# A change to a kernel

A Trainium2 kernel in raw Bass. Each change is traced through the code before it is run; then its result is given, and at the end why.

## The inputs

From the reference program:

~~~python
kernel_name = 'mk_perceiver_d2_seqx_r4_5978d6'
~~~

The reference program's inputs, by name, type and shape:

~~~text
x: float32 [2, 256, 256]
ctx_1024: float32 [2, 4096, 256]
fside_1x1xSxS2_0: float32 [1, 1, 256, 4096]
L0_xattn_Wq: float32 [256, 512]
L0_xattn_Wk: float32 [256, 512]
L0_xattn_Wv: float32 [256, 512]
L0_xattn_Wo: float32 [512, 256]
L0_xattn_bo: float32 [256]
L0_attn_Wq: float32 [256, 256]
L0_attn_Wk: float32 [256, 256]
L0_attn_Wv: float32 [256, 256]
L0_attn_Wb: float32 [256, 4]
L0_attn_Wgamma: float32 [256, 4]
L0_attn_rot_logit: float32 [4]
L0_attn_conv_q: float32 [256, 4]
L0_attn_conv_k: float32 [256, 4]
L0_attn_conv_v: float32 [256, 4]
L0_attn_o_norm_w: float32 [64]
L0_attn_Wo: float32 [256, 256]
L0_attn_frac_conv_w: float32 [4, 256, 2]
L0_attn_frac_gate_w: float32 [256, 1]
L0_attn_frac_gate_b: float32 [1]
L0_attn_mixer_norm_w: float32 [256]
L0_ffn_router_W: float32 [256, 15]
L0_ffn_router_b: float32 [15]
L0_ffn_sW1: float32 [256, 256]
L0_ffn_sb1: float32 [256]
L0_ffn_sW2: float32 [256, 256]
L0_ffn_sb2: float32 [256]
L0_ffn_eW1: float32 [15, 256, 256]
L0_ffn_eb1: float32 [15, 256]
L0_ffn_eW2: float32 [15, 256, 256]
L0_ffn_eb2: float32 [15, 256]
L1_xattn_Wq: float32 [1024, 256]
L1_xattn_Wk: float32 [1024, 256]
L1_xattn_Wv: float32 [1024, 256]
L1_xattn_Wp: float32 [256, 1024]
L1_attn_wq: float32 [256, 256]
L1_attn_bq: float32 [256]
L1_attn_wk: float32 [256, 256]
L1_attn_bk: float32 [256]
L1_attn_wv: float32 [256, 256]
L1_attn_bv: float32 [256]
L1_attn_wo: float32 [256, 256]
L1_attn_bo: float32 [256]
L1_ffn_wf: float32 [256, 256]
L1_ffn_uf: float32 [256, 256]
L1_ffn_bf: float32 [256]
L1_ffn_wi: float32 [256, 256]
L1_ffn_ui: float32 [256, 256]
L1_ffn_bi: float32 [256]
L1_ffn_wc: float32 [256, 256]
L1_ffn_uc: float32 [256, 256]
L1_ffn_bc: float32 [256]
L1_ffn_wo: float32 [256, 256]
L1_ffn_uo: float32 [256, 256]
L1_ffn_bo: float32 [256]
L1_ffn_in_c: float32 [256]
~~~

## The kernel

This version passes the check below. Parts that the changes do not touch are left out, as marked.

~~~python
from contextlib import ExitStack
import numpy as np
import concourse.bass as bass
from concourse import mybir
F32 = mybir.dt.float32
F32R = mybir.dt.float32r
I32 = mybir.dt.int32
ALU = mybir.AluOpType
ACT = mybir.ActivationFunctionType
AX = mybir.AxisListType
P = 128
FREE = 1
B, S, D, S2 = 2, 256, 256, 4096
T = B * S // P
DC = D // P
LN_EPS = 1e-5
class Core:
    def __init__(self, nc, stack):
# ... lines 19 to 23 left out
        self.ident = self.sb("ident", [P, P])
# ... lines 25 to 43 left out
def start(nc, c, a):
    cleared = c.sem("ident_cleared")
    with nc.Block() as block:
# ... lines 47 to 57 left out
        def _(pool):
            pool.memset(c.ident[:, :], 0.0).then_inc(cleared, 1)
            pool.wait_ge(cleared, 1)
            pool.affine_select(out=c.ident[:, :], in_=c.ident[:, :], compare_op=ALU.not_equal, fill=1.0,
# ... lines 62 to 83 left out
def norm_tensor(c, pe, k, bank=0):
    for t in range(T):
        pe.wait_ge(c.ln_rows, T * k + t + 1)
        for j in range(DC):
            last = pe.transpose(c.ps[:, bank + j, t * P:(t + 1) * P], c.XN[:, t, j * P:(j + 1) * P], c.ident[:, :])
# ... lines 89 to 101 left out
def cross_attention(nc, c, k, tag, wqkv, w_out, b_out, ctx_t, biased, heads, scale):
# ... lines 103 to 117 left out
    with ExitStack() as stack:
# ... lines 119 to 168 left out
        with nc.Block() as block:
# ... lines 170 to 207 left out
            def _(pe):
# ... lines 209 to 273 left out
                def turn(m, head, g):
# ... lines 275 to 278 left out
                    for kt in range(2):
                        for qt in range(2):
                            at = (2 * g + kt) * P
                            last = pe.transpose(c.ps[:, 4 + g % AHEAD, kt * S + qt * P:kt * S + (qt + 1) * P],
                                                E[:, qt, at:at + P], c.ident[:, :])
# ... lines 284 to 594 left out
def delta_rule(nc, c, k, a):
    H, HD, M = 4, 64, T * 4
    NCH = S // CH
    with ExitStack() as stack:
# ... lines 599 to 616 left out
        F = sb("fractal", [P, DC, T * P])
# ... lines 618 to 649 left out
        small_done, gates_done, gamma_rows, gamma_mean = (sem("small_done"), sem("gates_done"),
# ... lines 651 to 653 left out
        fractal_done, fractal_turned, fractal_kept = sem("fractal_done"), sem("fractal_turned"), sem("fractal_kept")
        frac_root, frac_scaled = sem("frac_root"), sem("frac_scaled")
        norm_sums, norm_roots = sem("norm_sums"), sem("norm_roots")
        q_ready, k_ready, v_ready = sem("q_ready"), sem("k_ready"), sem("v_ready")
        turned, turned_kept = sem("turned"), sem("turned_kept")
        grams, grams_kept = sem("grams"), sem("grams_kept")
        p_done, p_kept, x_done, x_kept = sem("p_done"), sem("p_kept"), sem("x_done"), sem("x_kept")
        uw_done, uw_kept = sem("uw_done"), sem("uw_kept")
        ws_done, ut_done, o_done, o_kept, ku_done, state_done = (
            sem("ws_done"), sem("ut_done"), sem("o_done"), sem("o_kept"), sem("ku_done"), sem("state_done"))
        o_sums, o_roots, o_ready, o_turned, o_turned_kept, core_done = (
            sem("o_sums"), sem("o_roots"), sem("o_ready"), sem("o_turned"), sem("o_turned_kept"), sem("core_done"))
        dve_step, pool_step, act_step = sem("dve_step"), sem("pool_step"), sem("act_step")
        def bank2(n):
            return c.ps[:, n:n + 2, :].rearrange("p a n -> p (a n)")
        def heads(v, n=HD):
            return v.rearrange("p (m d) -> p m d", d=n)
        def lane(h):
            return slice((h % 2) * HD, (h % 2) * HD + HD)
        def gram(kind, t, h):
            at = h // 2 * P
            return c.ps[:, 2 + 2 * kind + h % 2, at:at + P]
        def grams_of(kind, t):
            return c.ps[:, 2 + 2 * kind:4 + 2 * kind, 0:2 * P].rearrange(
                "p a (u n) -> p u a n", n=P)
        def step_at(n, b, h):
            at = (n % 2) * 2 * B * HD + (2 * b + h // 2) * HD
            return slice(at, at + HD)
        def step_of(bank, row, n, b):
            at = (n % 2) * 2 * B * HD + 2 * b * HD
            return c.ps[row, bank:bank + 2, at:at + 2 * HD].rearrange("p a (u d) -> p u a d", d=HD)
        def by_parity(v):
            return v.rearrange("p (u a) d -> p u a d", a=2)
        with nc.Block() as block:
            @block.sync
            def _(sync):
                for i, (to, what) in enumerate([
                    (W[:, :, :, :], a["delta_w"]), (CW[:, :, :, :], a["delta_conv"]), (W9[:, :, :], a["delta_w9"]),
                    (ANG[:, :, :, :], a["delta_angles"]), (MASK[:, :, :], a["delta_masks"]),
                    (ROWS[:, :, :], a["delta_rows"]), (FW[:, :, :, :], a["delta_frac"]),
                    (WO[:, :, :], a["L0_attn_Wo"].rearrange("(j p) n -> p j n", p=P)),
                    (MIX[:, :], a["L0_attn_rot_logit"].partition_broadcast(P)),
                    (GB[:, :], a["L0_attn_frac_gate_b"].partition_broadcast(P)),
                    (ONW[:, :], a["L0_attn_o_norm_w"].partition_broadcast(P)),
                    (MNW[:, :], a["L0_attn_mixer_norm_w"].partition_broadcast(P)),
                ]):
                    sync.dma_start(to, what).then_inc(w_in if i < 2 else loads, 16)
            @block.tensor
            def _(pe):
                norm_tensor(c, pe, k)
                pe.wait_ge(c.ln_ready, k + 1)
                pe.wait_ge(w_in, 16 * 2)
                for s in range(3):
                    for j in range(DC):
                        for i in range(DC):
                            last = pe.matmul(c.ps[:, 2 + 2 * s + j, :], W[:, s, i, j * P:(j + 1) * P],
                                             c.XNT[:, i, :], start=(i == 0), stop=(i == DC - 1))
                    last.then_inc(lin_done, 1)
                pe.wait_ge(loads, 16 * 10)
                for t in range(T):
                    for i in range(DC):
                        last = pe.matmul(c.ps[:, 0, t * 16:t * 16 + 9], c.XNT[:, i, t * P:(t + 1) * P],
                                         W9[:, i, :], start=(i == 0), stop=(i == DC - 1))
                last.then_inc(small_done, 1)
                for s in range(3):
                    pe.wait_ge(silu_done, s + 1)
                    for t in range(T):
                        for j in range(DC):
                            last = pe.transpose(bank2(2 + 2 * s)[:, t * D + j * P:t * D + (j + 1) * P],
                                                Y[:, s, j, t * P:(t + 1) * P], c.ident[:, :])
                    last.then_inc(rows_done, 1)
                pe.wait_ge(gamma_rows, T)
                pe.matmul(c.ps[:, 1, 0:M * 4], c.ones[:, :], GM[:, :, :, :].rearrange("p t c h -> p (t c h)"),
                          start=True, stop=True).then_inc(gamma_mean, 1)
                pe.wait_ge(v_ready, M)
                for s, (rows, ready) in enumerate([(Q, q_ready), (K, k_ready), (KB, k_ready)]):
                    pe.wait_ge(ready, max(s, 1))
                    for j in range(DC):
                        for t in range(T):
                            last = pe.transpose(c.ps[:, 2 + 2 * s + j, t * P:(t + 1) * P],
                                                rows[:, t * H + 2 * j:t * H + 2 * j + 2, :].rearrange("p m d -> p (m d)"),
                                                c.ident[:, :])
                    last.then_inc(turned, 1)
# ... lines 737 to 742 stand in the diff
                        for h in range(H):
                            last = pe.matmul(gram(kind, t, h),
# ... lines 745 to 757 stand in the diff
                        if T * lev + t >= 2:
                            pe.wait_ge(p_kept, T * lev + t - 1)
                        elif t < 2:
                            pe.wait_ge(grams_kept, 3 * T)
                        for h in range(H):
                            last = pe.matmul(c.ps[:, 2 + t % 2, h * P:(h + 1) * P], AT[:, t * H + h, :],
                                             X[:, t * H + h, :], start=True, stop=True)
                        last.then_inc(p_done, 1)
                    def join(t):
                        pe.wait_ge(p_kept, T * lev + t + 1)
                        if T * lev + t >= 2:
                            pe.wait_ge(x_kept, 2 * (T * lev + t - 1 + T))
                        for h in range(H if lev < 3 else 0):
                            pe.matmul(c.ps[:, 4 + t % 2, h * P:(h + 1) * P], XT[:, t * H + h, :],
                                      PR[:, t * H + h, :], start=True, stop=True)
                        for h in range(H):
                            last = pe.matmul(c.ps[:, 6 + t % 2, h * P:(h + 1) * P], PR[:, t * H + h, :],
                                             XT[:, t * H + h, :], start=True, stop=True)
                        last.then_inc(x_done, 1)
                    product(0)
                    for t in range(T):
                        if t + 1 < T:
                            product(t + 1)
                        join(t)
                pe.wait_ge(x_kept, 2 * T * 5)
                for m in range(M):
                    last = pe.matmul(bank2(2)[:, m * HD:(m + 1) * HD], XT[:, m, :], U[:, m, :],
                                     start=True, stop=True)
                last.then_inc(uw_done, 1)
                for h in range(H):
                    for t in range(T):
                        last = pe.matmul(c.ps[lane(h), 4 + h // 2, t * P:(t + 1) * P], KB[:, t * H + h, :],
                                         XT[:, t * H + h, :], start=True, stop=True)
                last.then_inc(uw_done, 1)
                pe.wait_ge(uw_kept, 2)
                for n in range(NCH):
                    row = slice(n % 4 * CH, n % 4 * CH + CH)
                    chains = [(b, h) for b in range(B) for h in range(H)]
                    def tile(b):
                        return 2 * b + n // 4
                    def tok(b):
                        return slice(tile(b) * P + n % 4 * CH, tile(b) * P + n % 4 * CH + CH)
                    def state(b, h):
                        return ST[lane(h), 2 * b + h // 2, :]
                    if n >= 1:
                        pe.wait_ge(state_done, n)
                        if n >= 3:
                            pe.wait_ge(ut_done, B * (n - 2))
                        for b, h in chains:
                            last = pe.matmul(c.ps[row, 2 + h % 2, step_at(n, b, h)], WT[lane(h), h // 2, tok(b)],
                                             state(b, h), start=True, stop=True)
                        last.then_inc(ws_done, 1)
                    if n >= 2:
                        pe.wait_ge(o_kept, B * (n - 1))
                    if n >= 1:
                        for b, h in chains:
                            pe.matmul(c.ps[row, 4 + h % 2, step_at(n, b, h)], CT[lane(h), 0, h // 2, tok(b)],
                                      state(b, h), start=(b == 0 and h < 2), stop=False, skip_group_check=True)
                        pe.wait_ge(ut_done, B * n)
                    for b, h in chains:
                        at = (b * H + h) * HD
                        last = pe.matmul(c.ps[lane(h), 6 + n % 2, (2 * b + h // 2) * HD:(2 * b + h // 2 + 1) * HD],
                                         K[row, tile(b) * H + h, :], U[row, tile(b) * H + h, :],
                                         start=True, stop=True)
                    last.then_inc(ku_done, 1)
                    for b, h in chains:
                        m = tile(b) * H + h
                        last = pe.matmul(c.ps[row, 4 + h % 2, step_at(n, b, h)], AQ[row, m, row], U[row, m, :],
                                         start=(n == 0 and b == 0 and h < 2), stop=True, skip_group_check=True)
                    last.then_inc(o_done, 1)
                pe.wait_ge(o_ready, 1)
                pe.wait_ge(fractal_kept, 1)
                for j in range(DC):
                    for t in range(T):
                        last = pe.transpose(c.ps[:, j, t * P:(t + 1) * P],
                                            O[:, t * H + 2 * j:t * H + 2 * j + 2, :].rearrange("p m d -> p (m d)"),
                                            c.ident[:, :])
                last.then_inc(o_turned, 1)
                pe.wait_ge(o_turned_kept, 1)
                for t in range(T):
# ... lines 838 to 842 left out
            def _(act):
# ... lines 844 to 853 left out
                act.activation(G9[:, :, 0:8], c.ps[:, 0, 0:T * 16].rearrange("p (t n) -> p t n", n=16)[:, :, 0:8],
                               ACT.Sigmoid).then_inc(gates_done, 1)
                act.activation(G9[:, :, 8], c.ps[:, 0, 0:T * 16].rearrange("p (t n) -> p t n", n=16)[:, :, 8],
                               ACT.Sigmoid, bias=GB[:, 0:1]).then_inc(gates_done, 1)
# ... lines 858 to 861 left out
                act.wait_ge(gates_done, 2)
                for m in range(M):
                    act.activation(U[:, m, :], bank2(6)[:, m * HD:(m + 1) * HD], ACT.Copy,
# ... lines 865 to 871 left out
                act.wait_ge(fractal_turned, 1)
                for t in range(T):
                    act.activation(FR[:, t, :], bank2(0)[:, t * D:(t + 1) * D], ACT.Square,
# ... lines 875 to 878 left out
                act.activation(U[:, :, :].rearrange("p m d -> p (m d)"), bank2(2), ACT.Copy).then_inc(uw_kept, 1)
# ... lines 880 to 892 left out
            def _(pool):
# ... lines 894 to 899 left out
                for j in range(DC):
                    st.add(pool.tensor_scalar(F[:, j, :], c.XNT[:, j, :], FS[:, j:j + 1], None, ALU.mult))
                for i in range(4):
# ... lines 903 to 908 left out
                    for j in range(DC):
                        f = F[:, j, :].rearrange("p (b n) -> p b n", b=B)
# ... lines 911 to 914 left out
                        else:
                            ins.then_inc(fractal_done, 1)
                    st.after()
            @block.vector
            def _(dve):
# ... lines 920 to 952 left out
                dve.wait_ge(gates_done, 2)
# ... lines 954 to 957 left out
                for s, out in enumerate([Q, K]):
                    dve.wait_ge(rows_done, s + 1)
                    src = heads(bank2(2 + 2 * s))
# ... lines 961 to 986 left out
                for par in range(2):
                    half = slice(par * HD, par * HD + HD)
                    mean = c.ps[half, 1, 0:M * 4].rearrange("p (tc h) -> p tc h", h=H)
                    dve.tensor_copy(GS[half, :, :, :].rearrange("p t c h -> p (t c) h"),
                                    mean[:, :, par::2]).then_inc(gates_done, 1)
                dve.wait_ge(k_ready, 1)
                dve.wait_ge(gates_done, 4)
# ... lines 994 to 999 left out
                eye = c.ident[:, :].unsqueeze(1).to_broadcast([P, H, P])
# ... lines 1001 to 1033 left out
                for t in range(T):
                    ins = dve.scalar_tensor_tensor(out=FR[:, t, :], in0=bank2(0)[:, t * D:(t + 1) * D],
# ... lines 1036 to 1077 left out
def experts(nc, c, k, a):
    N, TOP = 15, 3
    E = N + 1
    with ExitStack() as stack:
# ... lines 1082 to 1091 left out
        TRI = sb("before", [P, N, N])
# ... lines 1093 to 1122 left out
        with nc.Block() as block:
# ... lines 1124 to 1180 left out
            def _(pe):
# ... lines 1182 to 1216 left out
                for t in range(T):
                    last = pe.transpose(c.ps[0:E, 0, t * P:(t + 1) * P], CW[:, t, :], c.ident[:, :])
# ... lines 1219 to 1304 left out
def quantised_attention(nc, c, k, a):
# ... lines 1306 to 1308 left out
    with ExitStack() as stack:
# ... lines 1310 to 1354 left out
        ident_done, products, scores = sem("ident"), sem("products"), sem("scores")
# ... lines 1356 to 1359 left out
        with nc.Block() as block:
# ... lines 1361 to 1367 left out
            def _(pool):
                pool.tensor_copy(IB[:, :], c.ident[:, :]).then_inc(ident_done, 1)
# ... lines 1370 to 1381 left out
            def _(pe):
                calls = [0]
                def gather(n):
# ... lines 1385 to 1387 left out
                    pe.transpose(c.ps[0:n, 0, 0:P], COL[:, 0:n], c.ident[:, :]).then_inc(turned, 1)
# ... lines 1389 to 1441 left out
                for t in range(T):
                    for j in range(DC):
                        last = pe.transpose(c.ps[:, 2 + t // 2, t % 2 * D + j * P:t % 2 * D + (j + 1) * P],
                                            OF[:, j, t * P:(t + 1) * P], c.ident[:, :])
                last.then_inc(o_turned, 1)
            @block.vector
            def _(dve):
# ... lines 1449 to 1451 left out
                def gather(n, at):
# ... lines 1453 to 1456 left out
                    dve.tensor_scalar(DG[0:n, 0:n], c.ident[0:n, 0:n], MR[0:n, 0:1], None, ALU.mult).then_inc(diag, 1)
# ... lines 1458 to 1618 left out
def recurrent(nc, c, k, a):
    FG, IG, CG, OG = range(4)
    with ExitStack() as stack:
# ... lines 1622 to 1629 left out
        F = sb("gates", [P, 3, DC, S])
# ... lines 1631 to 1637 left out
        with nc.Block() as block:
# ... lines 1639 to 1644 left out
            def _(pe):
# ... lines 1646 to 1677 left out
                for t in range(T):
                    for j in range(DC):
                        last = pe.transpose(c.ps[:, 2 + t, j * P:(j + 1) * P], H[:, j, t * P:(t + 1) * P], c.ident[:, :])
                    last.then_inc(o_turned, 1)
            @block.scalar
            def _(act):
                norm_scalar(c, act, k)
                act.wait_ge(loads, 16 * 3)
                for t in range(B):
                    for n, gate in enumerate((FG, IG, CG)):
                        act.wait_ge(sums, 3 * t + n + 1)
                        for j in range(DC):
                            act.activation(F[:, gate, j, :], c.ps[:, bank(gate, j), t * S:(t + 1) * S],
# ... lines 1691 to 1697 left out
            def _(dve):
# ... lines 1699 to 1704 left out
                for t in range(B):
                    dve.wait_ge(gates, 6 * t + 6)
                    dve.tensor_tensor(TM[:, :, :], F[:, IG, :, :], F[:, CG, :, :], ALU.mult).then_inc(kept, 1)
                    dve.tensor_tensor(C[:, :, :], F[:, FG, :, :], C[:, :, :], ALU.mult).then_inc(kept, 1)
# ... lines 1709 to 1792 left out
~~~

## The check

Each version is built for the chip and then run in the instruction-level simulator with its race detector on. The run must end, and the outputs must be finite and agree with the reference within bounds. A version can fail by a data race, a semaphore race, a deadlock, NaN or inf, wrong values, a read of memory that it has not written, or a refusal by the build. The simulator fills memory that was never written with NaN and refuses most reads of bytes that still belong to an earlier tile. The race detector takes semaphore waits and drains, with what follows from them, as order. Queue order serves between TensorE's matmuls and transposes, except in the row-tile case below; on another engine it does not order a compute instruction's write after an earlier compute instruction's read, whatever the distance. It also counts as data races, when nothing orders them, two engines on one PSUM bank and 32-partition quadrant, reads included; two matmuls from different row tiles of one tiling mode into one bank and quadrant; and two Pool instructions in which different Q7 cores both read or both write the same 16 partitions, the cores being counted from each operand's start partition. A wait on an engine's compute instruction covers its earlier compute instructions. Most reads of SBUF or PSUM bytes last written under another tensor's name are refused, padding included.

## Change 1, to the kernel above

~~~diff
--- before.py
+++ after.py
@@ -737,6 +737,14 @@
                 pe.wait_ge(turned_kept, 3)
                 for t in range(T):
                     tok = slice(t * P, (t + 1) * P)
+                    if t == 1:
+                        pe.wait_ge(fractal_done, DC)
+                        pe.wait_ge(gates_done, 4)
+                        for u in range(T):
+                            for j in range(DC):
+                                last = pe.transpose(bank2(0)[:, u * D + j * P:u * D + (j + 1) * P],
+                                                    F[:, j, u * P:(u + 1) * P], c.ident[:, :])
+                        last.then_inc(fractal_turned, 1)
                     for kind, (left, right) in enumerate([(1, 2), (2, 1), (1, 0)]):
                         if t >= 1:
                             pe.wait_ge(grams_kept, 3 * (t - 1) + kind + 1)
@@ -745,13 +753,6 @@
                                              CT[lane(h), left, h // 2, tok], CT[lane(h), right, h // 2, tok],
                                              start=True, stop=True)
                         last.then_inc(grams, 1)
-                pe.wait_ge(fractal_done, DC)
-                pe.wait_ge(gates_done, 4)
-                for t in range(T):
-                    for j in range(DC):
-                        last = pe.transpose(bank2(0)[:, t * D + j * P:t * D + (j + 1) * P],
-                                            F[:, j, t * P:(t + 1) * P], c.ident[:, :])
-                last.then_inc(fractal_turned, 1)
                 for lev in range(4):
                     def product(t):
                         pe.wait_ge(x_kept, 2 * (T * lev + t + 1))
~~~

### Trace

**Step 1. Hunks.**
- Hunk 1 adds, inside the gram loop at `t == 1`, the waits `fractal_done >= DC` and `gates_done >= 4`. It then adds eight transposes of `F` into `bank2(0)` (PSUM banks 0 and 1) and one increment of `fractal_turned`. The inner loop variables are `u` and `j`.
- Hunk 2 removes the same waits, transposes and increment from after the gram loop, before `for lev in range(4)`.
- No buffer, semaphore or shape is new.

**Step 2. Loop variables and indices.** Could the inserted loop disturb the gram loop? `tok` is a slice computed from `t` before the insertion, and the insertion iterates over `u`, so `t` stays 1 and `tok` stays 128:256. `j` is not read by the gram body. `last` is reassigned by `last = pe.matmul(gram(kind, t, h), ...` before `last.then_inc(grams, 1)`. T = 2*256//128 = 4, so `t == 1` is met exactly once and `fractal_turned` still gets one increment. The destination columns are u*256 + j*128: u=0, j=0 gives 0:128; u=1, j=1 gives 384:512, ending bank 0; u=2, j=0 gives 512:640, the start of bank 1; u=3, j=1 gives 896:1024. Each 128-column output lies in one bank. Sources `F[:, j, u*128:(u+1)*128]` end at 512 = T*P. The operands are the same fp32 SBUF tile and identity as in the removed block, and the output is in PSUM, so they are legal.

**Step 3. Contents of banks 0 and 1 before the new position.** Which earlier accesses need to have finished?
- `norm_tensor(c, pe, k)` transposes into banks 0 and 1. The PE waits for `ln_ready`, k + 1, before using XNT. The evacuation that makes XNT is left out, but that wait and the later reuse of these banks stand ahead of the change in both orders.
- The `W9` matmuls write bank 0 columns up to 57. ACT reads them in two activations, each with `.then_inc(gates_done, 1)`.
- The gamma matmul writes bank 1, columns 0:64 (M = 16). DVE reads it in the `par` loop, once for each half, each copy with `.then_inc(gates_done, 1)`.

The visible total is 2 + 2 = 4, so `gates_done >= 4` needs all four reads to have ended. The transposes therefore meet no reader of banks 0 and 1 among the printed lines. PE writes to those banks are earlier in the same queue, full-height, and TensorE matmuls complete in program order.

**Step 4. Neighbours on the PE and PSUM banks.** `gram(kind, t, h)` uses bank 2 + 2*kind + h%2, that is banks 2 to 7. While the transposes run, DVE may be evacuating the t = 0 grams from banks 2 to 7; the transposes touch only 0 and 1, so no bank is shared. The grams use 64-row lanes: h even in rows 0–63, h odd in rows 64–127, in different banks by `h % 2`. The full-height transposes add no row-tile pair in one bank. The `has_written` bits cleared by the transposes are those of banks 0 and 1, where no accumulation group is open: the `W9` groups ended with `stop=(i == DC - 1)` and gamma was a single matmul.

**Step 5. Deadlock through `gates_done`.** Does any of the four increments need a gram that the PE now issues later? The ACT pair follows the small matmuls, already issued. ACT prints these increments before its `act.wait_ge(fractal_turned, 1)`. The DVE pair comes from the `par` loop, which stands before `dve.wait_ge(k_ready, 1)` and before `eye = ...`; it needs the gamma matmul, issued before the `turned` transposes. DVE itself passes `dve.wait_ge(gates_done, 4)` after its two increments, ahead of the code using `eye`. Hence 4 is reached with no gram from t = 1 on.

**Step 6. Deadlock through `fractal_done`.** Pool computes `F[:, j, :]` from `c.XNT` and `FS`, then steps four levels, and increments `fractal_done` in the `else` branch per j, giving DC = 2. Could Pool wait on something from grams t = 1..3? The printed Pool body has only its own steps; lines 894–899, 903–908 and 911–914 are left out. Its printed inputs are XNT, which exists before the QKV matmuls, and `FS`, whose writer is unseen. No printed line ties them to `grams_kept`, `p_kept` or `x_kept`. Pool cannot read PSUM, so it does not evacuate grams. The printed lines show no cycle. While the PE stalls, three t = 0 grams are already signalled, so DVE can evacuate them and reach `grams_kept` = 3; it then needs the t = 1 grams, which follow the Pool work.

**Step 7. Gram waits after the insertion.** At t = 1, kinds 0, 1, 2 wait for 1, 2, 3; at t = 3, for 7, 8, 9. These are unchanged. The last grams at t = 3 are protected before reuse by `elif t < 2: pe.wait_ge(grams_kept, 3 * T)` in `product`, value 12, for lev = 0. For lev = 0, t = 0 `join` into banks 4 and 6 follows `product(0)` and so also the value 12. The removed block supplied no grams wait, so its absence opens nothing. Its own two waits remain earlier in the PE queue and still precede all level matmuls.

**Step 8. Consumers released earlier.** `fractal_turned` can now reach 1 with only a few grams evacuated; before, the PE had passed `grams_kept >= 9`. Does ACT lean on that? ACT reads `bank2(0)` and writes `FR[:, t, :]` with Square. DVE's own read of `bank2(0)` into `FR` comes after lines 1001–1033, where its ordering wait on ACT is hidden but not changed. DVE's last earlier use of bank 1 ended by `gates_done` 4, which the transposes waited for, so ACT's Square cannot overlap it. An earlier user of `FR` or of the Square accumulator is not printed; the name appears in no other printed access. ACT's next printed write, `U` from `bank2(2)`, follows unseen lines 875–878, but its data comes from matmuls after `x_kept`, 2*T*5, that the level loop must feed first. Whether lines 875–878 carry the `uw_done` wait is unseen and unchanged.

**Step 9. Lifetime of banks 0 and 1 afterwards.** The results must survive until DVE reads them. Level products use 2 + t%2, joins 4–7, `uw` 2–5, the chunk loop 2–7. The next PE write to banks 0 and 1 is the `O` transposes, behind `pe.wait_ge(fractal_kept, 1)`. Nothing overwrites them earlier. `F` itself is final once `fractal_done` reaches 2, and nothing printed rewrites it afterwards.

**Step 10. Weighing.** No printed line gives a fault. The riskiest new access is the transpose write into banks 0 and 1 during the gram phase; it is closed by `pe.wait_ge(gates_done, 4)` against the ACT and DVE readers. The remaining risk is a hidden Pool dependency or a hidden earlier use of `FR`. The forecast is that the version passes with the same values.

Verdict before the run: it passes the check (chance of passing: 91 in 100).

### Result

The version passed the check.

## Why change 1 passed

A near version deadlocked:

~~~text
DeadlockException: Deadlock detected!
simulate(): machine quiescent with 64 timeline(s) still parked — deadlock:
  core 0 I-2456: parked on SemWait { wait: SyncWait { sync_type: semaphore, id: 168, ant_name: Some("delta_grams_kept"), wait_mode: sem_ge_imm, wait_value: Some(7), wait_reg: None }, receive_overhead_ns: 29 }
  core 0 I-3114: parked on SemWait { wait: SyncWait { sync_type: semaphore, id: 173, ant_name: Some("delta_uw_done"), wait_mode: sem_ge_imm, wait_value: Some(1), wait_reg: None }, receive_overhead_ns: 8 }
[cut]
~~~

From that version to this one:

~~~diff
--- before.py
+++ after.py
@@ -741,8 +741,8 @@
                         pe.wait_ge(fractal_done, DC)
                         pe.wait_ge(gates_done, 4)
-                        for t in range(T):
+                        for u in range(T):
                             for j in range(DC):
-                                last = pe.transpose(bank2(0)[:, t * D + j * P:t * D + (j + 1) * P],
-                                                    F[:, j, t * P:(t + 1) * P], c.ident[:, :])
+                                last = pe.transpose(bank2(0)[:, u * D + j * P:u * D + (j + 1) * P],
+                                                    F[:, j, u * P:(u + 1) * P], c.ident[:, :])
                         last.then_inc(fractal_turned, 1)
                     for kind, (left, right) in enumerate([(1, 2), (2, 1), (1, 0)]):
~~~

The move places a four-trip loop inside a loop over `t`, just ahead of `pe.wait_ge(grams_kept, 3 * (t - 1) + kind + 1)`. The line that keeps it right is `for u in range(T):`, which leaves `t` at 1. The next waits are then for 1, 2 and 3, and the t = 0 grams already issued can supply them.

The near version wrote `for t in range(T):` there. Python leaves `t` at 3, so the first wait after the transposes is 3 * 2 + 0 + 1 = 7. Only three grams have been issued, so `grams_kept` can reach at most 3. The message shows exactly this: `delta_grams_kept`, `wait_value: Some(7)`. The waiter on `delta_uw_done` at 1 is downstream, since those matmuls come after the level loop. It is likely ScalarE, past its `fractal_turned` wait. This cause comes from the code and the message; no skill page is needed.

The early write into banks 0 and 1 is guarded by `pe.wait_ge(gates_done, 4)`, which counts two ScalarE reads of bank 0 and two VectorE reads of bank 1. `pe.wait_ge(fractal_done, DC)` guards `F`. The next printed TensorE write to those banks waits for `fractal_kept`.

The trace in hindsight. Steps 2 and 7 decided it: `u` leaves `t` at 1, and the waits are 1, 2, 3 at t = 1 and 7, 8, 9 at t = 3. Steps 3 and 5 give the four `gates_done` increments and place them before any gram of t = 1. Step 9's bank ranges recount correctly. 

Step 6 rested on left-out Pool lines, including the condition of the branch that increments `fractal_done`. Step 8 rested on left-out ScalarE and VectorE lines around `FR` and `uw_done`. The pass settles both doubts for the simulator: Pool needs no later gram, and the earlier `fractal_turned` races with nothing that the detector sees. A run of this version on a chip: not run.

To carry over. When a block with its own Python loop is moved inside another loop, check that its variable does not rebind the outer one, and recompute each later semaphore wait that uses the outer variable against the increments already issued. Also check that the moved block's own waits can be met from work issued before its new place.
